# Graph attention, two graph layers, and skip-stepped LSTM with residual

A Trainium2 kernel in raw Bass, and a series of changes to it. Each change is traced through the code, then its result is given.

The first half pipelines groups of four graphs through layer norm, masked attention and two graph layers, leaving the result in `H_hi` and `H_lo`. The second half, for the batch of 64 graphs that fits its tables, runs LSTM steps (t, chunk) for skips 1 to 4 in diagonal order, so that step t - 1 of a chunk lies one diagonal before step t. For each step the tensor engine forms gate sums in four of the eight PSUM banks (three for `t == 0`), the scalar engine applies Sigmoid and Tanh, GPSIMD multiplies `sig_i` by `tanh_g` (the vector engine does so for `t == 0`), and the vector engine updates `cell` and the state. The gate buffers have two halves chosen by `it.buf`, the PSUM banks alternate by `it.par`, and counting semaphores order all of it. In skip 4, `OUT` items transpose finished chunks back and add them to `X`.

## The inputs

The reference program's inputs, by name, type and shape:

~~~text
x: float32 [64, 128, 128]
adj: float32 [128, 128]
L0_gnn_W: float32 [128, 384]
L1_gnn_Wg0: float32 [128, 128]
L1_gnn_bg0: float32 [128]
L1_gnn_Wg1: float32 [128, 128]
L1_gnn_bg1: float32 [128]
L1_gnn_Wih: float32 [4, 512, 128]
L1_gnn_Whh: float32 [4, 512, 128]
L1_gnn_bih: float32 [4, 512]
L1_gnn_bhh: float32 [4, 512]
~~~

## The kernel

This version passes the check below.

~~~python
from contextlib import ExitStack
import concourse.bass as bass
from concourse import mybir
F32 = mybir.dt.float32
F32R = mybir.dt.float32r
BF16 = mybir.dt.bfloat16
ALU = mybir.AluOpType
ACT = mybir.ActivationFunctionType
AX_X = mybir.AxisListType.X
ds = bass.ds
LN_EPS = 1e-5
MASKED = -1e30
BANK = 512
MAX_SKIP = 4
def gnn_block(
    nc: bass.Bass,
    x: bass.AP,
    adj: bass.AP,
    W_qkv: bass.AP,
    Wg0: bass.AP,
    bg0: bass.AP,
    Wg1: bass.AP,
    bg1: bass.AP,
    Wih: bass.AP,
    Whh: bass.AP,
    bih: bass.AP,
    bhh: bass.AP,
    out: bass.AP,
):
    B, N, D = x.shape
    P = 128
    assert N == P and D == P
    HEADS = 4
    HD = D // HEADS
    SCALE = float(HD) ** -0.5
    GB = BANK // N
    GROUPS = B // GB
    GT = GB * N
    GATES = 4
    BATCHES = {1: 4, 2: 8, 3: 8, 4: 16}
    CHUNKS = {p: B // cb for p, cb in BATCHES.items()}
    LOOPED = {1: 7, 2: 3, 3: 2, 4: 0}
    SLOTS = {1: 2, 2: 4, 3: 6, 4: 4}
    def slots_of(p, t, chunk):
        if p in (2, 3):
            return 2 * t + (t + chunk) % 2, 2 * (t - 1) + (t - 1 + chunk) % 2
        return chunk % SLOTS[p], chunk % SLOTS[p]
    OUT = "out"
    def width(p):
        return BATCHES[p] * (N // p)
    class Item:
        def __init__(self, p, t, chunk, n, par, buf, slots, later, steps, needs, ahead):
            self.needs, self.ahead = needs, ahead
            self.p, self.t, self.chunk, self.n = p, t, chunk, n
            self.par = par
            self.buf = buf
            self.slots = slots
            self.later, self.steps = later, steps
        def moved(self, rounds, items):
            later = sum(1 for i in items if i.t != 0)
            return Item(self.p, self.t, self.chunk + rounds * 2, self.n + rounds * len(items), self.par, self.buf, self.slots,
                        self.later + rounds * later, self.steps + rounds * len(items),
                        self.needs + rounds * self.ahead, self.ahead)
    segments = []
    number = 0
    later_steps = steps_before = 0
    done_at = {}
    def made(p, t, chunk):
        nonlocal number, later_steps, steps_before
        if t == OUT:
            needs = 0
        elif t:
            needs = done_at[p, t - 1, chunk]
        elif p > 1:
            ratio = BATCHES[p] // BATCHES[p - 1]
            needs = done_at[p - 1, p - 2, ratio * chunk + ratio - 1]
        else:
            needs = 0
        it = Item(p, t, chunk, number, number % 2, steps_before % 2, t != OUT and slots_of(p, t, chunk), later_steps, steps_before, needs, 0)
        if t != OUT:
            done_at[p, t, chunk] = steps_before + 1
        number += 1
        later_steps += t not in (0, OUT)
        steps_before += t != OUT
        return it
    def straight(p, t, chunk):
        segments.append((1, [made(p, t, chunk)]))
    for p in range(1, MAX_SKIP + 1):
        d, last_diagonal = 0, CHUNKS[p] + p - 2
        while d <= last_diagonal:
            if LOOPED[p] and d == CHUNKS[p] - 2 * LOOPED[p]:
                here = [(t, d + e - t) for e in range(2) for t in range(p)]
                assert len(here) % 2 == 0
                rounds = [[made(p, t, c + 2 * r) for t, c in here] for r in range(LOOPED[p])]
                for m, it in enumerate(rounds[0]):
                    it.ahead = rounds[1][m].needs - it.needs
                    assert all(it.needs + r * it.ahead >= rounds[r][m].needs for r in range(LOOPED[p]))
                    assert all(it.needs + r * it.ahead < rounds[r][m].steps for r in range(LOOPED[p]))
                segments.append((LOOPED[p], rounds[0]))
                d += 2 * LOOPED[p]
                continue
            for t in range(p):
                if 0 <= d - t < CHUNKS[p]:
                    straight(p, t, d - t)
            if p == MAX_SKIP and CHUNKS[p] <= d < last_diagonal:
                straight(p, OUT, d - CHUNKS[p])
            d += 1
    for chunk in range(CHUNKS[MAX_SKIP] - 2, CHUNKS[MAX_SKIP]):
        straight(MAX_SKIP, OUT, chunk)
    def walk(eng, visit):
        prev = None
        for rounds, items in segments:
            if rounds == 1:
                for it in items:
                    visit(it, prev)
                    prev = it
                continue
            assert prev.p == items[-1].p and prev.t == items[-1].t and prev.n + 1 == items[0].n
            with eng.Fori(0, rounds) as r:
                back = items[-1].moved(-1, items).moved(r, items)
                for it in items:
                    it = it.moved(r, items)
                    visit(it, back)
                    back = it
            prev = items[-1].moved(rounds - 1, items)
        visit(None, prev)
    with ExitStack() as ctx:
        def sb(name, shape, dt=F32):
            return ctx.enter_context(nc.sbuf_tensor(name, shape, dt))
        def sem(name):
            return ctx.enter_context(nc.semaphore(name))
        X = sb("X", [P, B, D])
        H_hi = sb("H_hi", [P, B * N], F32R)
        H_lo = sb("H_lo", [P, B * N], F32R)
        W_hi = sb("W_hi", [P, 2, MAX_SKIP, GATES * P], F32R)
        W_lo = sb("W_lo", [P, 2, MAX_SKIP, GATES * P], F32R)
        ident = sb("ident", [P, P])
        ident_bf = sb("ident_bf", [P, P], BF16)
        mask = sb("mask", [P, N], BF16)
        adj_sb = sb("adj_sb", [P, N])
        adjT = sb("adjT", [P, N])
        wqkv = sb("wqkv", [P, 3 * D])
        wg = sb("wg", [P, 2, D])
        bg_rows = sb("bg_rows", [1, 2, D])
        bg_hi = sb("bg_hi", [1, 2, D], F32R)
        bg_lo = sb("bg_lo", [1, 2, D], F32R)
        ones_row = sb("ones_row", [1, P], F32R)
        ones_f = sb("ones_f", [1, P])
        bias_rows = sb("bias_rows", [2 * MAX_SKIP * GATES, P])
        bias_2 = sb("bias_2", [P, 2 * MAX_SKIP * GATES])
        bias = sb("bias", [P, MAX_SKIP * GATES])
        stats = sb("stats", [P, 2, GB, 6])
        mv = sb("mv", [P, 2, GB, 2])
        veps = sb("veps", [P, 2, GB])
        rstd = sb("rstd", [P, 2, GB])
        minus_half = sb("minus_half", [P, GB])
        eps = sb("eps", [P, GB])
        pause = sb("pause", [P, 1])
        released = sb("released", [P, 2])
        rmax = sb("rmax", [P, HEADS * GB])
        rec = sb("rec", [P, GB * HEADS])
        STATE = max(SLOTS[p] * width(p) for p in range(1, MAX_SKIP + 1))
        S_hi = sb("S_hi", [P, STATE], F32R)
        S_lo = sb("S_lo", [P, STATE], F32R)
        arena = sb("arena", [P, 18 * BANK + STATE])
        at = [0]
        def take(n):
            v = arena[:, at[0]:at[0] + n]
            at[0] += n
            return v
        xn = take(GT).rearrange("p (b d) -> p b d", b=GB)
        xn2 = take(GT).rearrange("p (b d) -> p b d", b=GB)
        hT = take(GT)
        qT = take(GT)
        kT = take(GT)
        v_sb = take(2 * GB * HEADS * (HD + 1)).rearrange("p (s b h d) -> p s b h d", s=2, b=GB, h=HEADS)
        h2T = take(GT)
        h1T = take(GT)
        y_flat = take(GT)
        y_sb = y_flat.rearrange("p (b d) -> p b d", b=GB)
        att = take(GT)
        prob = take(HEADS * GT)
        probT = take(HEADS * GT).rearrange("p (h n) -> p h n", h=HEADS)
        C = MAX_SKIP * GATES
        wst = [X[:, B - 2 * C:B - C, :], X[:, B - C:B, :]]
        EARLY = (B - 2 * C) // GB
        at[0] = 0
        pair = lambda: take(2 * BANK).rearrange("p (s n) -> p s n", s=2)
        sig_i, tanh_g, sig_f, sig_o, ig, tanh_c, h_f = (pair() for _ in range(7))
        cell = take(STATE)
        h_out = take(4 * BANK).rearrange("p (s n) -> p s n", s=4)
        assert at[0] <= 18 * BANK + STATE
        ps = ctx.enter_context(nc.psum_tensor("ps", [P, 8, BANK], F32))
        psS = ps[:, 0:HEADS, :]
        psA = ps[:, 4, :]
        psB = ps[:, 5, :]
        psQ = ps[:, 6, :]
        psK = ps[:, 7, :]
        psO = ps[:, 6:8, :]
        x_loaded = sem("x_loaded")
        w_loaded = sem("w_loaded")
        lstm_w_loaded = sem("lstm_w_loaded")
        bg_loaded = sem("bg_loaded")
        ones_set = sem("ones_set")
        bg_hi_ready = sem("bg_hi_ready")
        bg_ready = sem("bg_ready")
        consts = sem("consts")
        pool_chain = sem("pool_chain")
        wT_done = sem("wT_done")
        w_hi_done = sem("w_hi_done")
        w_lo_done = sem("w_lo_done")
        adjT_done = sem("adjT_done")
        prep_done = sem("prep_done")
        var1 = sem("var1")
        rstd1 = sem("rstd1")
        var2 = sem("var2")
        rstd2 = sem("rstd2")
        veps1 = sem("veps1")
        veps2 = sem("veps2")
        stats1 = sem("stats1")
        stats2 = sem("stats2")
        xn_ready = sem("xn_ready")
        xnT_done = sem("xnT_done")
        hT_ready = sem("hT_ready")
        q_done = sem("q_done")
        q_ready = sem("q_ready")
        k_done = sem("k_done")
        k_ready = sem("k_ready")
        v_done = sem("v_done")
        v_ready = sem("v_ready")
        scores_done = sem("scores_done")
        max_ready = sem("max_ready")
        shifted = sem("shifted")
        exp_ready = sem("exp_ready")
        probT_done = sem("probT_done")
        probT_ready = sem("probT_ready")
        att_done = sem("att_done")
        rec_ready = sem("rec_ready")
        att_read = sem("att_read")
        x2_ready = sem("x2_ready")
        xn2_ready = sem("xn2_ready")
        xn2T_done = sem("xn2T_done")
        h2T_ready = sem("h2T_ready")
        y1_done = sem("y1_done")
        y1_ready = sem("y1_ready")
        z1_done = sem("z1_done")
        h1T_ready = sem("h1T_ready")
        y2_done = sem("y2_done")
        y2_ready = sem("y2_ready")
        z2_done = sem("z2_done")
        H_hi_ready = sem("H_hi_ready")
        H_ready = sem("H_ready")
        gate_sums = sem("gate_sums")
        gate_acts = sem("gate_acts")
        ig_ready = sem("ig_ready")
        fc_ready = sem("fc_ready")
        cells = sem("cells")
        tanhs = sem("tanhs")
        h_f_ready = sem("h_f_ready")
        s_hi_ready = sem("s_hi_ready")
        steps = sem("steps")
        h_sum = sem("h_sum")
        x_added = sem("x_added")
        out_ready = sem("out_ready")
        out_stored = sem("out_stored")
        block = ctx.enter_context(nc.Block())
        def tokens(T, it):
            p, size = it.p, BATCHES[it.p] * N
            v = T[:, ds(it.chunk * size, size)].rearrange("k (b n) -> k b n", n=N)
            return v[:, :, 0:N // p * p].rearrange("k b (w q) -> k b w q", q=p)[:, :, :, it.t]
        def slot(T, it, before=0):
            w = width(it.p)
            return T[:, it.slots[before] * w:(it.slots[before] + 1) * w]
        OUT_GROUPS = BATCHES[MAX_SKIP] // GB
        class Step:
            def __init__(self, k, at=None):
                at = k if at is None else at
                self.k, self.par, self.at = k, at % 2, at
                self.front, self.mid, self.back = at < GROUPS, 1 <= at <= GROUPS, 2 <= at
                self.next1, self.next2 = at + 1 < GROUPS, at + 2 < GROUPS
                self.prep = at == 1
        def pipeline(eng, iteration):
            iteration(Step(0))
            iteration(Step(1))
            iteration(Step(2))
            iteration(Step(3))
            with eng.Fori(0, (GROUPS - 6) // 2) as r:
                iteration(Step(r * 2 + 4, 4))
                iteration(Step(r * 2 + 5, 5))
            for k in range(GROUPS - 2, GROUPS + 2):
                iteration(Step(k))
        @block.sync
        def _(sp):
            def load(g):
                sp.dma_start(X[:, ds(g * GB, GB), :],
                             x[ds(g * GB, GB), :, :].rearrange("b n d -> n b d")).then_inc(x_loaded, 16)
            load(0)
            sp.dma_start(adj_sb[:], adj).then_inc(w_loaded, 16)
            sp.dma_start(bg_rows[:, 0, :], bg0.rearrange("(a n) -> a n", a=1)).then_inc(bg_loaded, 16)
            sp.dma_start(bg_rows[:, 1, :], bg1.rearrange("(a n) -> a n", a=1)).then_inc(bg_loaded, 16)
            sp.wait_ge(x_loaded, 16)
            load(1)
            sp.dma_start(wst[0], Wih.rearrange("p (c j) i -> j (p c) i", j=P)).then_inc(lstm_w_loaded, 16)
            sp.dma_start(wst[1], Whh.rearrange("p (c j) i -> j (p c) i", j=P)).then_inc(lstm_w_loaded, 16)
            with sp.Fori(2, EARLY) as g:
                sp.wait_ge(x_loaded, g * 16)
                load(g)
            sp.wait_ge(wT_done, 2 * MAX_SKIP)
            with sp.Fori(EARLY, GROUPS) as g:
                sp.wait_ge(x_loaded, g * 16)
                load(g)
            def store(g):
                sp.dma_start(out[ds(g * GB, GB), :, :].rearrange("b n d -> n b d"),
                             X[:, ds(g * GB, GB), :]).then_inc(out_stored, 16)
            with sp.Fori(0, GROUPS - OUT_GROUPS) as g:
                sp.wait_ge(x_added, g + 1)
                store(g)
            with sp.Fori(0, OUT_GROUPS) as g:
                sp.wait_ge(out_ready, g + 1)
                store(g + (GROUPS - OUT_GROUPS))
            sp.wait_ge(out_stored, 16 * GROUPS)
        @block.gpsimd
        def _(pool):
            g_ = nc.gpsimd
            g_.memset(minus_half[:], -0.5)
            g_.memset(eps[:], LN_EPS)
            g_.memset(ident[:], 0.0)
            g_.memset(v_sb[:, :, :, :, HD:HD + 1], 1.0).then_inc(pool_chain, 1)
            pool.wait_ge(pool_chain, 1)
            g_.affine_select(out=ident[:], in_=ident[:], compare_op=ALU.not_equal, fill=1.0, base=0,
                             pattern=[[-1, P]], channel_multiplier=1).then_inc(pool_chain, 1)
            pool.wait_ge(pool_chain, 2)
            g_.tensor_copy(ident_bf[:], ident[:]).then_inc(consts, 1)
            def rsqrt(layer, g, var, ve, done):
                pool.wait_ge(var, g + 1)
                g_.tensor_tensor(veps[:, layer, :], mv[:, layer, :, 1], eps[:], ALU.add).then_inc(ve, 1)
                pool.wait_ge(ve, g + 1)
                g_.tensor_tensor(rstd[:, layer, :], veps[:, layer, :], minus_half[:], ALU.pow).then_inc(done, 1)
            rsqrt(0, 0, var1, veps1, rstd1)
            rsqrt(0, 1, var1, veps1, rstd1)
            def iteration(s):
                if s.next2:
                    rsqrt(0, s.k + 2, var1, veps1, rstd1)
                if s.mid:
                    rsqrt(1, s.k - 1, var2, veps2, rstd2)
            pipeline(pool, iteration)
            def visit(it, prev):
                if it and it.t == OUT and it.chunk < CHUNKS[MAX_SKIP] - 1:
                    for j in range(OUT_GROUPS):
                        g = it.chunk * OUT_GROUPS + j
                        pool.wait_ge(gate_acts, it.n * 4 + (8 + j + 1))
                        xg = X[:, g * GB:(g + 1) * GB, :]
                        g_.tensor_tensor(xg, xg, h_out[:, j, :].rearrange("p (b d) -> p b d", b=GB), ALU.add)\
                            .then_inc(x_added, 1)
                elif it and it.t != 0 and it.t != OUT:
                    w = width(it.p)
                    pool.wait_ge(gate_acts, it.n * 4 + (8 + 2))
                    pool.wait_ge(cells, it.steps + 1)
                    g_.tensor_tensor(ig[:, it.buf, 0:w], sig_i[:, it.buf, 0:w], tanh_g[:, it.buf, 0:w], ALU.mult)\
                        .then_inc(ig_ready, 1)
            walk(pool, visit)
        @block.scalar
        def _(act):
            a_ = nc.scalar
            act.dma_start(wqkv[:], W_qkv).then_inc(w_loaded, 16)
            act.dma_start(bias_rows[0:C, :], bih.rearrange("p (c j) -> (p c) j", j=P)).then_inc(w_loaded, 16)
            act.dma_start(bias_rows[C:2 * C, :], bhh.rearrange("p (c j) -> (p c) j", j=P)).then_inc(w_loaded, 16)
            act.dma_start(wg[:, 0, :], Wg0).then_inc(w_loaded, 16)
            act.dma_start(wg[:, 1, :], Wg1).then_inc(w_loaded, 16)
            def exp(s, half):
                act.wait_ge(shifted, s.k * 2 - 1 + half)
                part = prob[:, 2 * half * GT:2 * (half + 1) * GT]
                a_.activation(part, part, ACT.Exp, scale=SCALE).then_inc(exp_ready, 1)
            def read_probT(s, half):
                act.wait_ge(probT_done, s.k * 2 - 1 + half)
                a_.activation(probT[:, 2 * half:2 * half + 2, :], psS[:, 2 * half:2 * half + 2, :], ACT.Copy)\
                    .then_inc(probT_ready, 1)
            act.wait_ge(xnT_done, 1)
            a_.activation(hT[:], psA, ACT.Relu).then_inc(hT_ready, 1)
            def iteration(s):
                k = s.k
                if s.front:
                    act.wait_ge(q_done, k + 1)
                    a_.activation(qT[:], psQ, ACT.Copy).then_inc(q_ready, 1)
                    act.wait_ge(v_done, k + 1)
                    if s.back:
                        act.wait_ge(att_done, k - 1)
                    a_.activation(v_sb[:, s.par, :, :, 0:HD], psA.rearrange("p (b h d) -> p b h d", b=GB, h=HEADS),
                                  ACT.Copy).then_inc(v_ready, 1)
                if s.mid:
                    exp(s, 0)
                if s.front:
                    act.wait_ge(k_done, k + 1)
                    a_.activation(kT[:], psK, ACT.Copy).then_inc(k_ready, 1)
                if s.back:
                    act.wait_ge(xn2T_done, k - 1)
                    a_.activation(h2T[:], psB, ACT.Relu).then_inc(h2T_ready, 1)
                if s.next1:
                    act.wait_ge(xnT_done, k + 2)
                    a_.activation(hT[:], psA, ACT.Relu).then_inc(hT_ready, 1)
                if s.prep:
                    for m in range(2 * MAX_SKIP):
                        act.wait_ge(wT_done, m + 1)
                        a_.activation(W_hi[:, m // MAX_SKIP, m % MAX_SKIP, :], ps[:, 5 + 2 * (m % 2), :], ACT.Copy)\
                            .then_inc(w_hi_done, 1)
                if s.mid:
                    read_probT(s, 0)
                    exp(s, 1)
                if s.back:
                    act.wait_ge(y1_done, k - 1)
                    a_.activation(y_flat, psB, ACT.Copy).then_inc(y1_ready, 1)
                    act.wait_ge(z1_done, k - 1)
                    a_.activation(h1T[:], psA, ACT.Relu).then_inc(h1T_ready, 1)
                if s.mid:
                    read_probT(s, 1)
                if s.back:
                    act.wait_ge(y2_done, k - 1)
                    a_.activation(y_flat, psB, ACT.Copy).then_inc(y2_ready, 1)
                    act.wait_ge(z2_done, k - 1)
                    a_.activation(H_hi[:, ds(k * GT - 2 * GT, GT)], psA, ACT.Relu).then_inc(H_hi_ready, 1)
            pipeline(act, iteration)
            act.wait_ge(H_ready, GROUPS)
            act.wait_ge(att_read, GROUPS)
            act.wait_ge(x2_ready, GROUPS)
            a_.activation(sig_i[:, 0, 0:1], bias[:, 0:1], ACT.Sigmoid).then_inc(gate_acts, 8)
            def tanh(it):
                act.wait_ge(cells, it.steps + (2 + 1))
                act.wait_ge(h_f_ready, it.steps + 1)
                a_.activation(tanh_c[:, it.buf, 0:width(it.p)], slot(cell, it), ACT.Tanh).then_inc(tanhs, 1)
            def gates(it, prev):
                w = width(it.p)
                for j, (gate, func, to) in enumerate(((0, ACT.Sigmoid, sig_i), (2, ACT.Tanh, tanh_g),
                                                      (1, ACT.Sigmoid, sig_f), (3, ACT.Sigmoid, sig_o))):
                    if it.t == 0 and gate == 1:
                        continue
                    if j == 0:
                        act.wait_ge(cells, it.steps + 1)
                    if j == 3:
                        act.wait_ge(h_f_ready, it.steps + 1)
                    act.wait_ge(gate_sums, it.n * 4 + (j + 1))
                    col = GATES * (it.p - 1) + gate
                    a_.activation(to[:, it.buf, 0:w], ps[:, 4 * it.par + j, 0:w], func, bias=bias[:, col:col + 1])\
                        .then_inc(gate_acts, 2 if it.t == 0 and j == 1 else 1)
                    if j == 0 and prev and prev.t != OUT:
                        tanh(prev)
            def visit(it, prev):
                if it and it.t != OUT:
                    gates(it, prev)
                elif prev and prev.t != OUT:
                    tanh(prev)
                if it and it.t == OUT and it.chunk < CHUNKS[MAX_SKIP] - 1:
                    for j in range(OUT_GROUPS):
                        act.wait_ge(gate_sums, it.n * 4 + (j + 1))
                        a_.activation(h_out[:, j, :], ps[:, 4 * it.par + j, :], ACT.Copy).then_inc(gate_acts, 1)
            walk(act, visit)
        @block.tensor
        def _(pe):
            mm = nc.tensor.matmul
            def transposed(to, src, n=GB):
                for b in range(n):
                    last = nc.tensor.transpose(to[:, b * P:(b + 1) * P], src[:, b, :], ident[:])
                return last
            pe.wait_ge(consts, 1)
            pe.wait_ge(w_loaded, 16 * 6)
            nc.tensor.transpose(ps[:, 0, 0:P], adj_sb[:], ident[:])
            nc.tensor.transpose(ps[:, 0, P:P + 2 * C], bias_rows[:], ident[0:2 * C, 0:2 * C]).then_inc(adjT_done, 1)
            def graph_linear(layer, hT_in):
                psB3 = psB.rearrange("p (b d) -> p b d", d=D)
                for part in (bg_hi, bg_lo):
                    mm(psB3, ones_row[:], part[:, layer, :].unsqueeze(1).to_broadcast([1, GB, D]),
                       start=part is bg_hi, stop=False)
                for b in range(GB):
                    l = mm(psB[:, b * D:(b + 1) * D], hT_in[:, b * N:(b + 1) * N], wg[:, layer, :],
                           start=False, stop=b == GB - 1)
                return l
            def graph_mix():
                for b in range(GB):
                    l = mm(psA[:, b * N:(b + 1) * N], y_sb[:, b, :], adjT[:], start=True, stop=True)
                return l
            def transpose_prob(s, half):
                pe.wait_ge(exp_ready, s.k * 2 - 1 + half)
                pv = prob.rearrange("p (h b n) -> p h b n", h=HEADS, b=GB)
                for h in (2 * half, 2 * half + 1):
                    l = transposed(psS[:, h, :], pv[:, h, :, :])
                l.then_inc(probT_done, 1)
            def attend(s, half):
                pe.wait_ge(probT_ready, s.k * 2 - 1 + half)
                for b in range(GB):
                    for h in (2 * half, 2 * half + 1):
                        o = (b % 2) * HEADS + h
                        l = mm(psO[:, b // 2, o * (HD + 1):(o + 1) * (HD + 1)], probT[:, h, b * N:(b + 1) * N],
                               v_sb[:, 1 - s.par, b, h, :], start=True, stop=True)
                return l
            def put_mask(heads):
                for h in heads:
                    mm(psS[:, h, :].rearrange("p (b n) -> p b n", n=N), ident_bf[:],
                       mask[:].unsqueeze(1).to_broadcast([P, GB, N]), start=True, stop=False)
            pe.wait_ge(xn_ready, 1)
            transposed(psA, xn).then_inc(xnT_done, 1)
            def iteration(s):
                k = s.k
                if s.front:
                    pe.wait_ge(hT_ready, k + 1)
                    if s.back:
                        pe.wait_ge(att_read, k - 1)
                    mm(psQ, wqkv[:, 0:D], hT[:], start=True, stop=True).then_inc(q_done, 1)
                    if s.at > 2:
                        pe.wait_ge(H_ready, k - 2)
                    for b in range(GB):
                        l = mm(psA[:, b * D:(b + 1) * D], hT[:, b * N:(b + 1) * N], wqkv[:, 2 * D:3 * D],
                               start=True, stop=True)
                    l.then_inc(v_done, 1)
                    mm(psK, wqkv[:, D:2 * D], hT[:], start=True, stop=True).then_inc(k_done, 1)
                if s.back:
                    pe.wait_ge(xn2_ready, k - 1)
                    transposed(psB, xn2).then_inc(xn2T_done, 1)
                if s.next1:
                    pe.wait_ge(xn_ready, k + 2)
                    pe.wait_ge(v_ready, k + 1)
                    transposed(psA, xn).then_inc(xnT_done, 1)
                if s.prep:
                    pe.wait_ge(lstm_w_loaded, 32)
                    pe.wait_ge(k_ready, k + 1)
                    for m in range(2 * MAX_SKIP):
                        if m >= 2:
                            pe.wait_ge(w_lo_done, m - 1)
                        w = wst[m // MAX_SKIP][:, GATES * (m % MAX_SKIP):GATES * (m % MAX_SKIP + 1), :]
                        transposed(ps[:, 5 + 2 * (m % 2), :], w).then_inc(wT_done, 1)
                if s.mid:
                    transpose_prob(s, 0)
                if s.back:
                    pe.wait_ge(h2T_ready, k - 1)
                    if s.at == 2:
                        pe.wait_ge(bg_ready, 1)
                    graph_linear(0, h2T).then_inc(y1_done, 1)
                if s.mid:
                    if s.front:
                        pe.wait_ge(k_ready, k + 1)
                        pe.wait_ge(v_ready, k + 1)
                    if s.prep:
                        pe.wait_ge(w_lo_done, 2 * MAX_SKIP)
                    attend(s, 0)
                if s.back:
                    pe.wait_ge(y1_ready, k - 1)
                    if s.next1:
                        pe.wait_ge(hT_ready, k + 2)
                    elif not s.front:
                        pe.wait_ge(H_ready, k - 2)
                    graph_mix().then_inc(z1_done, 1)
                if s.mid:
                    transpose_prob(s, 1)
                if s.back:
                    pe.wait_ge(h1T_ready, k - 1)
                    graph_linear(1, h1T).then_inc(y2_done, 1)
                if s.front:
                    if not s.mid:
                        pe.wait_ge(prep_done, 1)
                    put_mask((0, 1))
                if s.mid:
                    attend(s, 1).then_inc(att_done, 1)
                if s.back:
                    pe.wait_ge(y2_ready, k - 1)
                    graph_mix().then_inc(z2_done, 1)
                if s.front:
                    put_mask((2, 3))
                    pe.wait_ge(k_ready, k + 1)
                    for b in range(GB):
                        for h in range(HEADS):
                            l = mm(psS[:, h, b * N:(b + 1) * N], qT[h * HD:(h + 1) * HD, b * N:(b + 1) * N],
                                   kT[h * HD:(h + 1) * HD, b * N:(b + 1) * N], start=False, stop=b == GB - 1)
                    l.then_inc(scores_done, 1)
            pipeline(pe, iteration)
            def visit(it, prev):
                if it is None:
                    return
                if it.t == OUT:
                    for j in range(OUT_GROUPS):
                        pe.wait_ge(gate_acts, it.n * 4 + (j + 1))
                        pe.wait_ge(h_sum, it.chunk * OUT_GROUPS + (j + 1))
                        transposed(ps[:, 4 * it.par + j, :], h_out[:, j, :].rearrange("p (b n) -> p b n", b=GB))\
                            .then_inc(gate_sums, 1)
                    return
                w = width(it.p)
                if it.p == 1:
                    pe.wait_ge(H_ready, it.chunk + 1)
                else:
                    pe.wait_ge(steps, it.needs)
                x_hi, x_lo = tokens(H_hi, it), tokens(H_lo, it)
                for j, gate in enumerate((0, 2, 1, 3)):
                    if it.t == 0 and gate == 1:
                        continue
                    pe.wait_ge(gate_acts, it.n * 4 + (j + 1))
                    to = ps[:, 4 * it.par + j, 0:w]
                    to3 = to.rearrange("k (b w) -> k b w", b=BATCHES[it.p])
                    wx = slice(gate * P, (gate + 1) * P)
                    terms = [(to3, W_hi[:, 0, it.p - 1, wx], x_hi), (to3, W_hi[:, 0, it.p - 1, wx], x_lo),
                             (to3, W_lo[:, 0, it.p - 1, wx], x_hi)]
                    if it.t:
                        s_hi, s_lo = slot(S_hi, it, before=1), slot(S_lo, it, before=1)
                        terms += [(to, W_hi[:, 1, it.p - 1, wx], s_hi), (to, W_hi[:, 1, it.p - 1, wx], s_lo),
                                  (to, W_lo[:, 1, it.p - 1, wx], s_hi)]
                    for m, (o, wt, v) in enumerate(terms):
                        l = mm(o, wt, v, start=m == 0, stop=m == len(terms) - 1)
                    l.then_inc(gate_sums, 2 if it.t == 0 and j == 1 else 1)
            walk(pe, visit)
        @block.vector
        def _(dve):
            v_ = nc.vector
            def moments(layer, g, stats_ready, var):
                for b in range(GB):
                    l = v_.bn_stats(stats[:, layer, b, :], X[:, ds(g * GB + b, 1), :].rearrange("p a d -> p (a d)"))
                l.then_inc(stats_ready, 1)
                dve.wait_ge(stats_ready, g + 1)
                v_.memset(pause[:], 0.0)
                for b in range(GB):
                    l = v_.bn_aggr(mv[:, layer, b, :], stats[:, layer, b, :])
                l.then_inc(var, 1)
            def normalize(layer, g, to, rstd_ready, ready):
                dve.wait_ge(rstd_ready, g + 1)
                for b in range(GB):
                    l = v_.tensor_scalar(to[:, b, :], X[:, ds(g * GB + b, 1), :].rearrange("p a d -> p (a d)"),
                                         mv[:, layer, b, 0:1], rstd[:, layer, b:b + 1], ALU.subtract, ALU.mult)
                l.then_inc(ready, 1)
            dve.wait_ge(x_loaded, 16)
            moments(0, 0, stats1, var1)
            normalize(0, 0, xn, rstd1, xn_ready)
            dve.wait_ge(x_loaded, 32)
            moments(0, 1, stats1, var1)
            dve.wait_ge(xnT_done, 1)
            normalize(0, 1, xn, rstd1, xn_ready)
            v_.memset(ones_f[:], 1.0).then_inc(ones_set, 1)
            dve.wait_ge(adjT_done, 1)
            v_.tensor_scalar(mask[:], adj_sb[:], 0.0, MASKED, ALU.is_equal, ALU.mult)
            v_.tensor_copy(adjT[:], ps[:, 0, 0:P])
            v_.tensor_copy(bias_2[:], ps[:, 0, P:P + 2 * C]).then_inc(prep_done, 1)
            dve.wait_ge(prep_done, 1)
            v_.tensor_tensor(bias[:], bias_2[:, 0:C], bias_2[:, C:2 * C], ALU.add)
            dve.wait_ge(bg_loaded, 32)
            dve.wait_ge(ones_set, 1)
            v_.tensor_copy(ones_row[:], ones_f[:])
            v_.tensor_copy(bg_hi[:], bg_rows[:]).then_inc(bg_hi_ready, 1)
            dve.wait_ge(bg_hi_ready, 1)
            v_.tensor_tensor(bg_lo[:], bg_rows[:], bg_hi[:].bitcast(F32), ALU.subtract).then_inc(bg_ready, 1)
            s3 = psS.rearrange("p h (b n) -> p (h b) n", n=N)
            o4 = psO[:, :, 0:2 * HEADS * (HD + 1)].rearrange("p a (c d) -> p a c d", d=HD + 1)
            r3 = rec[:].rearrange("p (a c) -> p a c", a=2)
            def shift(s, half):
                part = slice(2 * half * GB, 2 * (half + 1) * GB)
                v_.tensor_reduce(rmax[:, part], s3[:, part, :], AX_X, ALU.max).then_inc(max_ready, 1)
                dve.wait_ge(max_ready, s.k * 2 - 1 + half)
                v_.tensor_tensor(prob.rearrange("p (c n) -> p c n", n=N)[:, part, :], s3[:, part, :],
                                 rmax[:, part].unsqueeze(2).to_broadcast([P, 2 * GB, N]), ALU.subtract)\
                    .then_inc(shifted, 1)
            def iteration(s):
                k = s.k
                if s.mid:
                    dve.wait_ge(scores_done, k)
                    shift(s, 0)
                    shift(s, 1)
                if s.prep:
                    for m in range(2 * MAX_SKIP):
                        dve.wait_ge(w_hi_done, m + 1)
                        v_.tensor_tensor(W_lo[:, m // MAX_SKIP, m % MAX_SKIP, :], ps[:, 5 + 2 * (m % 2), :],
                                         W_hi[:, m // MAX_SKIP, m % MAX_SKIP, :].bitcast(F32), ALU.subtract)\
                            .then_inc(w_lo_done, 1)
                if s.next2:
                    dve.wait_ge(x_loaded, k * 16 + 48)
                    moments(0, k + 2, stats1, var1)
                    dve.wait_ge(xnT_done, k + 2)
                    normalize(0, k + 2, xn, rstd1, xn_ready)
                if s.mid:
                    dve.wait_ge(att_done, k)
                    v_.reciprocal(r3, o4[:, :, :, HD]).then_inc(rec_ready, 1)
                    dve.wait_ge(rec_ready, k)
                    v_.tensor_tensor(att.rearrange("p (a c d) -> p a c d", a=2, d=HD), o4[:, :, :, 0:HD],
                                     r3.unsqueeze(3).to_broadcast([P, 2, 2 * HEADS, HD]), ALU.mult).then_inc(att_read, 1)
                    dve.wait_ge(att_read, k)
                    xg = X[:, ds(k * GB - GB, GB), :]
                    v_.tensor_tensor(xg, xg, att.rearrange("p (b d) -> p b d", b=GB), ALU.add).then_inc(x2_ready, 1)
                    dve.wait_ge(x2_ready, k)
                    moments(1, k - 1, stats2, var2)
                if s.back:
                    dve.wait_ge(H_hi_ready, k - 1)
                    at_ = ds(k * GT - 2 * GT, GT)
                    v_.scalar_tensor_tensor(H_lo[:, at_], psA, 0.0, H_hi[:, at_].bitcast(F32),
                                            ALU.max, ALU.subtract).then_inc(H_ready, 1)
                if s.mid:
                    normalize(1, k - 1, xn2, rstd2, xn2_ready)
            pipeline(dve, iteration)
            dve.wait_ge(gate_acts, 8)
            v_.memset(released[:, 0:1], 0.0).then_inc(cells, 2)
            v_.memset(released[:, 1:2], 0.0).then_inc(h_f_ready, 2)
            def cell_part(it):
                w = width(it.p)
                c = slot(cell, it)
                dve.wait_ge(gate_acts, it.n * 4 + (8 + 2 if it.t == 0 else 8 + 3))
                if it.t == 0:
                    v_.tensor_tensor(c, sig_i[:, it.buf, 0:w], tanh_g[:, it.buf, 0:w], ALU.mult).then_inc(cells, 1)
                    return
                v_.tensor_tensor(c, sig_f[:, it.buf, 0:w], slot(cell, it, before=1), ALU.mult).then_inc(fc_ready, 1)
                dve.wait_ge(fc_ready, it.later + 1)
                dve.wait_ge(ig_ready, it.later + 1)
                v_.tensor_tensor(c, c, ig[:, it.buf, 0:w], ALU.add).then_inc(cells, 1)
            def state(it):
                w = width(it.p)
                dve.wait_ge(gate_acts, it.n * 4 + (8 + 4))
                dve.wait_ge(tanhs, it.steps + 1)
                v_.tensor_tensor(h_f[:, it.buf, 0:w], sig_o[:, it.buf, 0:w], tanh_c[:, it.buf, 0:w], ALU.mult)\
                    .then_inc(h_f_ready, 1)
            def split(it):
                h = h_f[:, it.buf, 0:width(it.p)]
                if it.t == it.p - 1:
                    hi, lo = tokens(H_hi, it), tokens(H_lo, it)
                    h = h.rearrange("k (b w) -> k b w", b=BATCHES[it.p])
                else:
                    hi, lo = slot(S_hi, it), slot(S_lo, it)
                dve.wait_ge(h_f_ready, it.steps + (2 + 1))
                v_.tensor_scalar(hi, h, 1.0, None, ALU.mult).then_inc(s_hi_ready, 1)
                dve.wait_ge(s_hi_ready, it.steps + 1)
                v_.tensor_tensor(lo, h, hi.bitcast(F32), ALU.subtract).then_inc(steps, 1)
            def whole(it):
                dve.wait_ge(steps, it.steps + 1)
                for j in range(OUT_GROUPS):
                    g = it.chunk * OUT_GROUPS + j
                    if it.chunk:
                        dve.wait_ge(x_added, g - OUT_GROUPS + 1)
                    at_ = slice(g * GT, (g + 1) * GT)
                    v_.tensor_tensor(h_out[:, j, :], H_hi[:, at_].bitcast(F32), H_lo[:, at_].bitcast(F32), ALU.add)\
                        .then_inc(h_sum, 1)
            def visit(it, prev):
                if prev and prev.t != OUT:
                    state(prev)
                    if not (it and it.t == 0):
                        split(prev)
                if it and it.t != OUT:
                    cell_part(it)
                if prev and prev.t != OUT:
                    if it and it.t == 0:
                        split(prev)
                    if prev.p == MAX_SKIP and prev.t == prev.p - 1:
                        whole(prev)
                if it and it.t == OUT and it.chunk == CHUNKS[MAX_SKIP] - 1:
                    for j in range(OUT_GROUPS):
                        g = it.chunk * OUT_GROUPS + j
                        dve.wait_ge(gate_sums, it.n * 4 + (j + 1))
                        xg = X[:, g * GB:(g + 1) * GB, :]
                        v_.tensor_tensor(xg, xg, ps[:, 4 * it.par + j, :].rearrange("p (b d) -> p b d", b=GB), ALU.add)\
                            .then_inc(out_ready, 1)
            walk(dve, visit)
_INS = ['x', 'adj', 'L0_gnn_W', 'L1_gnn_Wg0', 'L1_gnn_bg0', 'L1_gnn_Wg1', 'L1_gnn_bg1', 'L1_gnn_Wih', 'L1_gnn_Whh',
        'L1_gnn_bih', 'L1_gnn_bhh']
def kernel(**inputs):
    import numpy as _np
    import concourse.bacc as _bacc
    from concourse import mybir as _mybir
    from concourse.bass_utils import run_bass_kernel_spmd as _run
    nc = _bacc.Bacc("TRN2", target_bir_lowering=False, num_devices=1)
    arrays, args = {}, []
    for name in _INS:
        a = _np.ascontiguousarray(inputs[name])
        arrays[f"in_{name}_dram"] = a
        args.append(nc.dram_tensor(f"in_{name}_dram", a.shape, _mybir.dt.from_np(a.dtype), kind="ExternalInput").ap())
    shape = inputs['x'].shape
    args.append(nc.dram_tensor("out_0_dram", shape, _mybir.dt.float32, kind="ExternalOutput").ap())
    gnn_block(nc, *args)
    r = _run(nc, [arrays], core_ids=[0])
    return r.results[0]["out_0_dram"]
~~~

## The check

Each version is built for the chip and then run in the instruction-level simulator with its race detector on. The run must end, and the outputs must be finite and agree with the reference within bounds. A version can fail by a data race (a PSUM bank conflict among them), a semaphore race, a deadlock, NaN or inf, wrong values, a read of memory that it has not written, or a refusal by the build. The simulator fills memory that was never written with NaN and refuses most reads of bytes that still belong to an earlier tile.

## Change 1, to the kernel above

~~~diff
--- before.py
+++ after.py
@@ -423,11 +423,7 @@
             act.wait_ge(att_read, GROUPS)
             act.wait_ge(x2_ready, GROUPS)
             a_.activation(sig_i[:, 0, 0:1], bias[:, 0:1], ACT.Sigmoid).then_inc(gate_acts, 8)
-            def tanh(it):
-                act.wait_ge(cells, it.steps + (2 + 1))
-                act.wait_ge(h_f_ready, it.steps + 1)
-                a_.activation(tanh_c[:, it.buf, 0:width(it.p)], slot(cell, it), ACT.Tanh).then_inc(tanhs, 1)
-            def gates(it, prev):
+            def gates(it):
                 w = width(it.p)
                 for j, (gate, func, to) in enumerate(((0, ACT.Sigmoid, sig_i), (2, ACT.Tanh, tanh_g),
                                                       (1, ACT.Sigmoid, sig_f), (3, ACT.Sigmoid, sig_o))):
@@ -441,13 +437,14 @@
                     col = GATES * (it.p - 1) + gate
                     a_.activation(to[:, it.buf, 0:w], ps[:, 4 * it.par + j, 0:w], func, bias=bias[:, col:col + 1])\
                         .then_inc(gate_acts, 2 if it.t == 0 and j == 1 else 1)
-                    if j == 0 and prev and prev.t != OUT:
-                        tanh(prev)
             def visit(it, prev):
                 if it and it.t != OUT:
-                    gates(it, prev)
-                elif prev and prev.t != OUT:
-                    tanh(prev)
+                    gates(it)
+                if prev and prev.t != OUT:
+                    w = width(prev.p)
+                    act.wait_ge(cells, prev.steps + (2 + 1))
+                    act.wait_ge(h_f_ready, prev.steps + 1)
+                    a_.activation(tanh_c[:, prev.buf, 0:w], slot(cell, prev), ACT.Tanh).then_inc(tanhs, 1)
                 if it and it.t == OUT and it.chunk < CHUNKS[MAX_SKIP] - 1:
                     for j in range(OUT_GROUPS):
                         act.wait_ge(gate_sums, it.n * 4 + (j + 1))
@@ -701,14 +698,12 @@
                 dve.wait_ge(fc_ready, it.later + 1)
                 dve.wait_ge(ig_ready, it.later + 1)
                 v_.tensor_tensor(c, c, ig[:, it.buf, 0:w], ALU.add).then_inc(cells, 1)
-            def state(it):
+            def state_part(it):
                 w = width(it.p)
+                h = h_f[:, it.buf, 0:w]
                 dve.wait_ge(gate_acts, it.n * 4 + (8 + 4))
                 dve.wait_ge(tanhs, it.steps + 1)
-                v_.tensor_tensor(h_f[:, it.buf, 0:w], sig_o[:, it.buf, 0:w], tanh_c[:, it.buf, 0:w], ALU.mult)\
-                    .then_inc(h_f_ready, 1)
-            def split(it):
-                h = h_f[:, it.buf, 0:width(it.p)]
+                v_.tensor_tensor(h, sig_o[:, it.buf, 0:w], tanh_c[:, it.buf, 0:w], ALU.mult).then_inc(h_f_ready, 1)
                 if it.t == it.p - 1:
                     hi, lo = tokens(H_hi, it), tokens(H_lo, it)
                     h = h.rearrange("k (b w) -> k b w", b=BATCHES[it.p])
@@ -728,15 +723,10 @@
                     v_.tensor_tensor(h_out[:, j, :], H_hi[:, at_].bitcast(F32), H_lo[:, at_].bitcast(F32), ALU.add)\
                         .then_inc(h_sum, 1)
             def visit(it, prev):
-                if prev and prev.t != OUT:
-                    state(prev)
-                    if not (it and it.t == 0):
-                        split(prev)
                 if it and it.t != OUT:
                     cell_part(it)
                 if prev and prev.t != OUT:
-                    if it and it.t == 0:
-                        split(prev)
+                    state_part(prev)
                     if prev.p == MAX_SKIP and prev.t == prev.p - 1:
                         whole(prev)
                 if it and it.t == OUT and it.chunk == CHUNKS[MAX_SKIP] - 1:
~~~

The change moves each step's Tanh on the scalar engine behind all the gates of the next step, and has the vector engine run `cell_part(it)` before the whole of `state_part(prev)`. Two things are to be checked: whether the waits on `h_f_ready`, `tanhs` and `steps` can all be met in the new order, and whether `cell_part(it)` leaves intact the `cell` slot that the Tanh of `prev` reads.

Both memsets of `released` add 2, so the waits of `gates` at step s, `cells` and `h_f_ready` for s + 1, ask for step s - 2 only. `state_part` of s - 2 runs in the vector visit of the next item, s - 1 or an `OUT`, and the Tanh it waits for is issued in the scalar visit of that item, ahead of `gates(it)` for s. The matmuls wait `steps` for `it.needs`; for t above 0 the producer (t - 1, same chunk) stands one diagonal back, two steps or more, as in (0,0), (0,1), (1,0), and for t == 0 past skip 1 it lies in the skip before, further back. Every wait is met by an earlier visit, or by work of the same visit that does not depend on it.

Before `cell_part(it)` the vector engine has waited `tanhs` through s - 2, so its slot must differ from that of s - 1. Skip 1 alternates `chunk % 2`. In skips 2 and 3, `2 * t + (t + chunk) % 2` differs for neighbours, which have another t or a chunk one apart. Skip 4 has four slots for four chunks, and neighbours have different chunks. At skip boundaries the last slot starts at column 512, 1024 or 1680, and the next step writes below column 512. The Tanh of `prev` reads its own cell.

Verdict: it passes the check.

Result: the version passed the check.

## Change 2, on top of change 1

~~~diff
--- before.py
+++ after.py
@@ -40,9 +40,9 @@
     BATCHES = {1: 4, 2: 8, 3: 8, 4: 16}
     CHUNKS = {p: B // cb for p, cb in BATCHES.items()}
     LOOPED = {1: 7, 2: 3, 3: 2, 4: 0}
-    SLOTS = {1: 2, 2: 4, 3: 6, 4: 4}
+    SLOTS = {1: 2, 2: 2, 3: 6, 4: 4}
     def slots_of(p, t, chunk):
-        if p in (2, 3):
+        if p == 3:
             return 2 * t + (t + chunk) % 2, 2 * (t - 1) + (t - 1 + chunk) % 2
         return chunk % SLOTS[p], chunk % SLOTS[p]
     OUT = "out"
~~~

The change gives skip 2 two state slots in place of four, so that both of its steps use slot `chunk % 2` in `cell`, `S_hi` and `S_lo`. Two things are to be checked: whether the matmuls have read a slot of `S_hi` and `S_lo` before `state_part` rewrites it, and whether the Tanh of `prev` has read its `cell` slot before `cell_part(it)` writes that slot.

In skip 2 only `t == 0` steps write `S_hi` and `S_lo`, since `it.t == it.p - 1` goes to `tokens(H_hi, it)`. Slot c % 2, written by (0, c), is read by the matmuls of (1, c) and rewritten by (0, c + 2). That `state_part` first waits `gate_acts` for `it.n * 4 + (8 + 4)`, its own item's full count, and those activations follow the ones of (1, c), each of which waited for that item's `gate_sums`. The matmuls have read the slot.

For `cell`, the items run (0,0), (0,1), (1,0), (0,2). Chunks 0 and 2 share slot 0, so `it` = (0,2) writes the slot of `prev` = (1,0). Its `cell_part` waits `gate_acts` only for the 8 + 2 count, met by the activation at `j == 1`. The scalar engine issues the Tanh of (1,0) after the gate at `j == 3`. The vector engine's last `tanhs` wait covers (0,1). Nothing orders the Tanh's read before the product's write: the two race, and the Tanh can read chunk 2's cell.

Verdict: it fails with a data race.

Result: the version failed with a data race.

~~~text
RaceCondition: Single-core race (core 0)
WRITE(arena) without proper synchronization with prior op READ(arena) which is Activation instruction #302, but this WRITE is only synchronized with Activation instructions through #300.
Prior Instruction I-850 : ACT Activation wait:S[h_f_ready]>=R[Activation_tmp_829] out=[dt.float32@arena_set+5120:[[11264, 128], [1, 512]]] in=[dt.float32@arena_set+7168:[[11264, 128], [1, 512]], 0, 1, 0] func=ActivationFunctionType.Tanh  update:S[tanhs]++1
Current Instruction I-4551 : DVE TensorTensor wait:S[gate_acts]>=R[DVE_tmp_4548] out=[dt.float32@arena_set+7168:[[11264, 128], [1, 512]]] in=[dt.float32@arena_set+512:[[11264, 128], [1, 512]], dt.float32@arena_set+1536:[[11264, 128], [1, 512]]] op=AluOpType.mult  update:S[cells]++1
~~~

## Change 3, on top of change 1

~~~diff
--- before.py
+++ after.py
@@ -444,7 +444,7 @@
                     w = width(prev.p)
                     act.wait_ge(cells, prev.steps + (2 + 1))
                     act.wait_ge(h_f_ready, prev.steps + 1)
-                    a_.activation(tanh_c[:, prev.buf, 0:w], slot(cell, prev), ACT.Tanh).then_inc(tanhs, 1)
+                    a_.activation(tanh_c[:, prev.par, 0:w], slot(cell, prev), ACT.Tanh).then_inc(tanhs, 1)
                 if it and it.t == OUT and it.chunk < CHUNKS[MAX_SKIP] - 1:
                     for j in range(OUT_GROUPS):
                         act.wait_ge(gate_sums, it.n * 4 + (j + 1))
@@ -593,7 +593,7 @@
                     terms = [(to3, W_hi[:, 0, it.p - 1, wx], x_hi), (to3, W_hi[:, 0, it.p - 1, wx], x_lo),
                              (to3, W_lo[:, 0, it.p - 1, wx], x_hi)]
                     if it.t:
-                        s_hi, s_lo = slot(S_hi, it, before=1), slot(S_lo, it, before=1)
+                        s_hi, s_lo = slot(S_hi, it), slot(S_lo, it)
                         terms += [(to, W_hi[:, 1, it.p - 1, wx], s_hi), (to, W_hi[:, 1, it.p - 1, wx], s_lo),
                                   (to, W_lo[:, 1, it.p - 1, wx], s_hi)]
                     for m, (o, wt, v) in enumerate(terms):
~~~

The change indexes the Tanh output `tanh_c` by `prev.par` instead of `prev.buf`, and has the recurrent matmuls read the step's own slot of `S_hi` and `S_lo`. Two things are to be checked: whether `prev.par` selects the half of `tanh_c` that `state_part` reads by `it.buf`, and whether `slot(S_hi, it)` and `slot(S_lo, it)` hold the state that step `t - 1` of the same chunk left.

`par` is `number % 2` and `buf` is `steps_before % 2`, and `steps_before` does not count `OUT` items. Up to the first `OUT` item of skip 4 the two are equal, and `prev.par` picks the half that `state_part` reads. Between the first and second `OUT` items they differ: for steps (2,3) and (3,2) of skip 4, steps 69 and 70, the Tanh fills the half that `state_part` does not read. That is a fault, but a late one.

For skip 2 `slots_of` gives item (1,0) its own slot 2 + 1 % 2 = 3, and slot 0, which (0,0) filled, as the one before. The matmuls now take slot 3, columns 1536 to 2047 of `S_hi`. `state_part` fills `S_hi` only where `it.t != it.p - 1`: skip 1 sends its state to `H_hi`, and the `t == 0` steps of skip 2 use slots 0 and 1. Item (1,0), step 18, has the schedule's first recurrent matmuls, and they read columns that were never written. Step 18 comes long before step 69, so this fault is met first.

Verdict: it reads memory that it has not written, or goes out of bounds.

Result: the version read memory that it had not written, or went out of bounds.

~~~text
RuntimeError: Attempt to read data for sbuf tensor S_hi (id: 36) accessed memory that's uninitialized
~~~

## Change 4, to the kernel above

~~~diff
--- before.py
+++ after.py
@@ -356,7 +356,7 @@
                     w = width(it.p)
                     pool.wait_ge(gate_acts, it.n * 4 + (8 + 2))
                     pool.wait_ge(cells, it.steps + 1)
-                    g_.tensor_tensor(ig[:, it.buf, 0:w], sig_i[:, it.buf, 0:w], tanh_g[:, it.buf, 0:w], ALU.mult)\
+                    g_.tensor_tensor(ig[:, it.par, 0:w], sig_i[:, it.par, 0:w], tanh_g[:, it.par, 0:w], ALU.mult)\
                         .then_inc(ig_ready, 1)
             walk(pool, visit)
         @block.scalar
~~~

The change has the GPSIMD product index `ig`, `sig_i` and `tanh_g` by `it.par` instead of `it.buf`. Two things are to be checked: whether `it.par` equals `it.buf` at every item for which the product runs, so that it meets the halves `gates` writes and `cell_part` reads, and whether the waits on `gate_acts` and `cells` order the product against the other accesses to the halves it touches.

`number` counts every item, while `steps_before += t != OUT` leaves `OUT` items out. `par` and `buf` therefore agree until the first `OUT` item, number 69 for 64 graphs. Item 70, (2,3) of skip 4, is step 69 with `par` 0 and `buf` 1; item 71, (3,2), is step 70 with `par` 1 and `buf` 0. At item 70 `gates` fills halves 1 and `cell_part` reads `ig` half 1, but the product works in halves 0, on step 68's values.

The next writer of `sig_i` half 0 is the `j == 0` Sigmoid of item 71. It waits `cells` for 71, which with the initial 2 is the cell of step 68. The product of step 69 shows in `cells` only at 72, through `ig_ready` and that step's cell. Its `gate_sums` wait adds nothing: the matmuls of item 71 wait `gate_acts` for 285, a copy of item 69, and `steps` for 68. The Sigmoid can overwrite `sig_i` while GPSIMD still reads it, a data race. The wrong `ig` half is a second fault, visible only once outputs are compared.

Verdict: it fails with a data race.

Result: the version failed with a data race.

~~~text
RaceCondition: Single-core race (core 0)
WRITE(arena) without proper synchronization with prior op READ(arena) which is Pool instruction #113, but this WRITE is only synchronized with Pool instructions through #108.
Prior Instruction I-403 :  PL TensorTensor wait:S[cells]>=70 out=[dt.float32@arena_set+4096:[[11264, 128], [1, 512]]] in=[dt.float32@arena_set:[[11264, 128], [1, 512]], dt.float32@arena_set+1024:[[11264, 128], [1, 512]]] op=AluOpType.mult  update:S[ig_ready]++1
Current Instruction I-1424 : ACT Activation wait:S[gate_sums]>=285 out=[dt.float32@arena_set:[[11264, 128], [1, 512]]] in=[dt.float32@ps_set+2048:[[4096, 128], [1, 512]], dt.float32@bias_set+12:[[16, 128], [1, 1]], 1, 0] func=ActivationFunctionType.Sigmoid  update:S[gate_acts]++1
~~~
